# A change to a kernel

A Trainium2 kernel in raw Bass. Each change is traced through the code before it is run; then its result is given, and at the end why.

## The inputs

From the reference program:

~~~python
kernel_name = 'mk_conv_attn_hybrid_d4_conv_nchw512_r4_b388df'
~~~

The reference program's inputs, by name, type and shape:

~~~text
x: float32 [16, 128, 16, 16]
L0_conv_wq_r: float32 [128]
L0_conv_wv_r: float32 [64, 128]
L0_conv_w_up: float32 [128, 64]
L0_conv_wq_l: float32 [64, 128]
L0_conv_wv_l: float32 [64, 128]
L1_conv_W_fc: float32 [384, 128]
L1_conv_b_fc: float32 [384]
L1_conv_W_last: float32 [128, 128]
L1_conv_b_last: float32 [128]
L2_attn_Wq: float32 [128, 128]
L2_attn_Wk: float32 [128, 128]
L2_attn_Wv: float32 [128, 128]
L2_attn_Wo: float32 [128, 128]
L2_ffn_gate_weight: float32 [16, 128]
L2_ffn_w1: float32 [16, 512, 128]
L2_ffn_w2: float32 [16, 128, 512]
L3_attn_Wq: float32 [128, 128]
L3_attn_Wk: float32 [128, 128]
L3_attn_Wv: float32 [128, 128]
L3_attn_Wo: float32 [128, 128]
L3_attn_bo: float32 [128]
L3_ffn_Ws: float32 [128, 8]
L3_ffn_bs: float32 [8]
L3_ffn_W1: float32 [8, 128, 512]
L3_ffn_b1: float32 [8, 512]
L3_ffn_W2: float32 [8, 512, 128]
L3_ffn_b2: float32 [8, 128]
~~~

## The kernel

This version passes the check below. Parts that the changes do not touch are left out, as marked.

~~~python
import concourse.bass as bass
from concourse import mybir
from contextlib import ExitStack, contextmanager
FP32 = mybir.dt.float32
FP32R = mybir.dt.float32r
BF16 = mybir.dt.bfloat16
INT32 = mybir.dt.int32
UINT32 = mybir.dt.uint32
ALU = mybir.AluOpType
ACT = mybir.ActivationFunctionType
AX = mybir.AxisListType
C = 128
IMAGES, N = 16, 256
TOKENS = IMAGES * N
TILES = TOKENS // 128
H, D = 8, 16
# ... lines 17 to 19 left out
F = 512
FC = F // 128
E2, K2 = 16, 2
E3, K3 = 8, 1
GN_EPS, LN_EPS, LINEAR_EPS = 1e-5, 1e-5, 0.001
MASKED = -1e30
def slot_tiles(experts, taken):
# ... lines 27 to 47 stand in the diff
        count[0] += 1
        instruction.then_inc(sem, 1)
        engine.wait_ge(sem, count[0])
    return link
def spatial_gate(nc, x, x_in, w, xf, tokens, consts, ps):
    with stage(nc, "gate") as (sb, sem):
# ... lines 54 to 56 left out
        mean, dev, square, spread, rstd, peak, total, pooled, gate, summed, vw, halves = (
# ... lines 58 to 63 left out
        turned = sb("turned", [128, 3, 128])
# ... lines 65 to 99 left out
        with nc.Block() as block:
            @block.tensor
            def _(pe):
                for i, name in enumerate(("wv_r", "w_up", "wq_l")):
                    rows, cols = w[name].shape
# ... lines 105 to 131 left out
                nc.tensor.transpose(ps[0:C2, 4, 0:IMAGES], q_small[:], consts["ident"][0:IMAGES, 0:IMAGES])\
# ... lines 133 to 158 left out
            def _(act):
                act.wait_ge(var_ready, 1)
                nc.scalar.activation(square, dev, ACT.Sqrt).then_inc(std_ready, 1)
                for m in range(IMAGES // 2):
# ... lines 163 to 165 left out
                    for a in range(2):
                        b = 2 * m + a
                        last = nc.scalar.activation(prob[:, m % 2, a, :], ps[:, 1 + m % 2, a * N:(a + 1) * N], ACT.Exp,
                                                    bias=peak[:, b:b + 1], accum_out=total[:, b:b + 1])
                    last.then_inc(prob_ready, 1)
                act.wait_ge(small_on_pe, 2)
                nc.scalar.activation(gate, ps[:, 0, 32:32 + IMAGES], ACT.Sigmoid).then_inc(small_on_act, 1)
# ... lines 173 to 182 left out
                for m in range(IMAGES // 2 + 2):
                    if m + 1 < IMAGES // 2:
                        take_place(m + 1)
                    if 1 <= m <= IMAGES // 2:
                        act.wait_ge(out_ready, m)
                        nc.scalar.activation(xf[:, (2 * m - 2) * N:2 * m * N], out[:, (m - 1) % 2, :],
                                             ACT.Copy).then_inc(xf_ready, 1)
                    if m >= 2:
                        act.wait_ge(out_turned, m - 1)
                        nc.scalar.activation(tokens[:, 4 * m - 8:4 * m - 4, :].rearrange("p a c -> p (a c)"),
# ... lines 193 to 198 stand in the diff
                        pool.wait_ge(pooled_part, m - 1)
                    nc.gpsimd.tensor_tensor(weighted[:, m % 2], prob[:, m % 2], xn[:, 2 * m:2 * m + 2, :],
                                            ALU.mult).then_inc(weighted_ready, 1)
                for m in range(IMAGES // 2):
                    pool.wait_ge(gated_ready, m + 1)
                    if m >= 2:
                        pool.wait_ge(xf_ready, m - 1)
                        pool.wait_ge(out_turned, m - 1)
                    nc.gpsimd.tensor_tensor(out[:, m % 2, :], gated[:, m % 2].rearrange("p a n -> p (a n)"),
                                            x[:, 2 * m:2 * m + 2, :].rearrange("p b n -> p (b n)"),
                                            ALU.add).then_inc(out_ready, 1)
            @block.vector
            def _(dve):
# ... lines 212 to 215 left out
                nc.vector.tensor_copy(turned[:, 2, 0:C2], ps[:, 7, 256:256 + C2]).then_inc(weights_ready, 1)
                nc.vector.tensor_copy(wq_wide[:], w["wq_r"][:, 0:1].to_broadcast([128, 128])).then_inc(weights_ready, 1)
                for b in range(IMAGES):
                    if b % 4 == 0:
                        dve.wait_ge(x_in[b // 4], 16)
                    last = nc.vector.bn_stats(stats[:, b, :], x[:, b, :])
                last.then_inc(stats_ready, 1)
# ... lines 223 to 226 left out
                last = nc.vector.tensor_tensor(dev, even, odd, ALU.subtract)
                last.then_inc(mean_ready, 1)
# ... lines 229 to 238 left out
                nc.vector.tensor_tensor(spread, spread, square, ALU.add).then_inc(spread_ready, 1)
                dve.wait_ge(grouped, 2)
                nc.vector.tensor_scalar(dev, ps[:, 0, 0:IMAGES], 1.0 / N, GN_EPS, ALU.mult,
                                        ALU.add).then_inc(var_ready, 1)
                dve.wait_ge(std_ready, 1)
                link(nc.vector.reciprocal(rstd, square))
                for b in range(IMAGES):
                    nc.vector.tensor_scalar(xn[:, b, :], x[:, b, :], group_mean[:, b:b + 1], rstd[:, b:b + 1],
                                            ALU.subtract, ALU.mult).then_inc(xn_ready, 1)
# ... lines 248 to 296 left out
def attend(nc, xf, tokens, rows, table, weights, consts, q_bias, key_scales, v_bias, o_bias, pick, window_mask, gate,
           logits, ps):
    ident = consts["ident"]
# ... lines 300 to 303 left out
    COUNT = 2 * IMAGES
    SLOTS = 4 * COUNT
    SCORE, KEY_SCORE, PROJECT, HEADS, TURN, MISC = 0, 2, 4, 5, 6, 7
    with stage(nc, "attend") as (sb, sem):
# ... lines 308 to 371 left out
        def tiles(m):
            return (2 * (m % 2), 2 * (m % 2) + 1), m // 2
        with nc.Block() as block:
            @block.sync
            def _(sp):
                sp.wait_ge(zero_row_set, 1)
                sp.dma_start(table[0:1, :], zero_row[:]).then_inc(table_written, 16)
                for k in range(IMAGES):
                    sp.wait_ge(rows_ready, IMAGES + k + 1)
                    sp.dma_start(table[1 + N * k:1 + N * (k + 1), :].rearrange("(a p) c -> p a c", p=128),
                                 rows[:, 2 * k:2 * k + 2, :]).then_inc(table_written, 16)
                sp.wait_ge(table_written, 16 * (IMAGES + 1))
            @block.gpsimd
            def _(pool):
                nc.gpsimd.memset(zero_row[:], 0.0).then_inc(zero_row_set, 1)
                nc.gpsimd.memset(parts[:].bitcast(FP32), 0.0).then_inc(zeros_set, 1)
                nc.gpsimd.memset(vaug[:], 0.0).then_inc(zeros_set, 1)
# ... lines 389 to 394 stand in the diff
                                            o_bias[:, None, :].to_broadcast([128, 8, C]), ALU.add)\
                        .then_inc(bias_added, 1)
# ... lines 397 to 408 left out
                def normalise_rows(n):
# ... lines 410 to 415 left out
                    for a in range(2):
                        t = 2 * image(n) + a
                        last = nc.gpsimd.tensor_scalar(rows[:, t, :], tokens[:, t, :], spread[:, n % 2, a, 0:1],
                                                       rstd[:, n % 2, a:a + 1], ALU.subtract, ALU.mult)
                    last.then_inc(rows_ready, 1)
# ... lines 421 to 426 left out
            def _(pe):
# ... lines 428 to 450 left out
                def score_pairs(s):
# ... lines 452 to 462 left out
                    def by_query(i, piece):
                        n, m = s // 4, s % 4
                        groups, odd = tiles(m)
                        rows = slice(32 * groups[i], 32 * groups[i] + 32)
                        a, from_, width, at = piece
# ... lines 468 to 470 left out
                    def less_maximum(i, block):
                        n, m = t // 4, t % 4
                        groups, odd = tiles(m)
                        rows = slice(32 * groups[i], 32 * groups[i] + 32)
                        b, from_, width, at = block
# ... lines 476 to 675 left out
            def _(dve):
# ... lines 677 to 681 left out
                def take_values(n):
# ... lines 683 to 689 left out
                    for a in range(2):
                        out = vaug[:, n % 3, a, :, :, 0:16]
                        got = ps[:, PROJECT, a * 128:(a + 1) * 128].rearrange("p (r g d) -> p g r d", g=2, d=D)
                        if windowed(n):
                            last = nc.vector.tensor_copy(out, got)
                        else:
                            last = nc.vector.tensor_tensor(
                                out, got, v_bias[:].rearrange("p (r g d) -> p g r d", g=2, d=D), ALU.add)
                    last.then_inc(vaug_ready, 1)
                def maximum(s):
# ... lines 700 to 702 left out
                    last = nc.vector.tensor_reduce(out=negmax[:, s // 4 % 2, :, r:r + 2, odd].rearrange("p a r -> p r a"),
# ... lines 704 to 719 left out
                def normalise(n):
                    dve.wait_ge(heads_turned, n + 1)
                    turned = ps[:, TURN, :].rearrange("p (g a r d) -> p g a r d", g=2, a=2, r=4)
# ... lines 723 to 727 left out
                    for a in range(2):
                        nc.vector.tensor_tensor(
                            normed[:, a].rearrange("p (r g d) -> p g r d", g=2, d=D), turned[:, :, a, :, 0:16],
                            recip[:].rearrange("p (g a r) -> p g a r", g=2, a=2)[:, :, a, :, None]
                            .to_broadcast([128, 2, 4, 16]), ALU.mult).then_inc(normed_ready, 1)
                def add_out(n):
# ... lines 734 to 736 left out
                    at = tokens[:, 2 * image(n):2 * image(n) + 2, :]
                    nc.vector.tensor_tensor(at, at, ps[:, PROJECT, N:2 * N].rearrange("p (a c) -> p a c", a=2),
                                            ALU.add).then_inc(tokens_ready, 1)
                def measure_rows(n):
                    dve.wait_ge(tokens_ready, n + 1)
                    for a in range(2):
                        last = nc.vector.bn_stats(stats[:, n % 2, a, :], tokens[:, 2 * image(n) + a, :])
                    last.then_inc(stats_ready, 1)
# ... lines 745 to 747 left out
                    for a in range(2):
                        last = nc.vector.bn_aggr(spread[:, n % 2, a, :], stats[:, n % 2, a, :])
                    last.then_inc(spread_ready, 1)
# ... lines 751 to 757 left out
                for s in range(4 * (COUNT + 7)):
# ... lines 759 to 772 left out
                    if j == 3:
                        if runs(n + 1):
# ... lines 775 to 781 stand in the diff
    with stage(nc, "linear") as (sb, sem):
        full = sb("full", [128, 2, 2, N])
# ... lines 784 to 836 left out
            return 0 <= n < IMAGES
        SLOTS = range(-6, 2 * (IMAGES + 6))
# ... lines 839 to 844 stand in the diff
                                 rows[:, 2 * n:2 * n + 2, :]).then_inc(table_written, 16)
                sp.wait_ge(table_written, 16 * IMAGES)
            @block.gpsimd
            def _(pool):
                nc.gpsimd.memset(power[:], -0.5).then_inc(zeros_set, 1)
# ... lines 850 to 855 stand in the diff
                        .then_inc(added, 1)
                    pool.wait_ge(added, n + 1)
                    nc.gpsimd.tensor_tensor(out[:, n % 2], out[:, n % 2], power[:], ALU.pow).then_inc(done, 1)
                def add_bias(n):
                    pool.wait_ge(in_normed, n + 1)
                    at = tokens[:, 2 * n:2 * n + 2, :]
# ... lines 862 to 880 left out
            def _(pe):
# ... lines 882 to 1078 left out
            def _(dve):
# ... lines 1080 to 1130 left out
                def add_out(n):
# ... lines 1132 to 1134 left out
                    at = tokens[:, 2 * n:2 * n + 2, :]
# ... lines 1136 to 1160 left out
BODY = 8
# ... lines 1162 to 1171 left out
def take_turned(nc, act, xT, turned, up_done, xT_ready, ps, bank, s, r):
    act.wait_ge(turned, s + 1)
    if past(s, 4):
        act.wait_ge(up_done, s - 3)
    nc.scalar.activation(xT[:, r % 4, :], ps[:, bank + r % 2, 0:128], ACT.Copy).then_inc(xT_ready, 1)
def fetch_weights(nc, dve, weights, own, ring, tile_expert, used, own_ready, s, r):
    e = dve.value_load(tile_expert[0:1, bass.ds(s, 1)], min_val=0, max_val=weights.shape[1] - 1)
    if past(s, ring):
        dve.wait_ge(used, s - ring + 1)
# ... lines 1181 to 1188 left out
        mm = nc.tensor.matmul(ps[:, bank + r % 2, c * 128:(c + 1) * 128], own[:, r % ring, c * 128:(c + 1) * 128],
                              xT[:, r % 4, :], start=True, stop=True)
    mm.then_inc(up_done, 1)
def ordering(nc, sb, sem, experts, taken, tiles, given, bias, consts, tile_expert, source, ps, spare, weight,
             counts=None, tile_choice=None, target=None):
    CHUNK = 16
    CHUNKS = taken * TILES // CHUNK
    COUNT, TOTAL, INDEX = 0, 1, 6
# ... lines 1197 to 1200 left out
    logits = sb("logits", wide) if bias is not None else given
# ... lines 1202 to 1207 left out
    number16 = sb("number16", [128, 128], BF16)
# ... lines 1209 to 1213 left out
    place = sb("place", [128, taken, TILES])
    place_int = sb("place_int", [128, 3, taken, TILES], INT32)
    lane16 = sb("lane16", [128, taken, TILES], BF16)
    tile16 = sb("tile16", [128, taken, TILES], BF16)
    room, room_too = (kept.bitcast(BF16) for kept in spare)
# ... lines 1219 to 1225 stand in the diff
    own_expert = sb("own_expert", [128, 1])
    share = sb("share", [128, TILES])
    counts_cast = sem("counts_cast")
# ... lines 1229 to 1232 left out
    tile_hot_ready = sem("tile_hot_ready")
    own_numbers = sem("own_numbers")
    tile_numbers = sem("tile_numbers")
# ... lines 1236 to 1239 left out
    def over(ap, shape=None):
        return ap.to_broadcast(shape or wide)
    def cast_constants(pool):
        nc.gpsimd.tensor_tensor(before16[:], consts["before"][:], consts["ones"][:], ALU.subtract)
        nc.gpsimd.tensor_copy(ones16[:], consts["ones"][:])
        nc.gpsimd.tensor_copy(number16[:], consts["tile"][:])
# ... lines 1246 to 1258 stand in the diff
        flat = select[:].rearrange("p t e -> p e t")
        for bank, of in ((COUNT, before16), (TOTAL, ones16)):
            mm = nc.tensor.matmul(ps[:, bank, 0:TILES * experts].rearrange("p (e t) -> p e t", e=experts), of[:],
                                  flat, start=True, stop=True)
        mm.then_inc(counted, 1)
    def invert(pe):
        for q in range(CHUNKS):
# ... lines 1266 to 1273 stand in the diff
        act.wait_ge(gap_ready, 1)
        if taken == 2:
            nc.scalar.activation(first[:], first[:], ACT.Exp).then_inc(exp_ready, 1)
# ... lines 1277 to 1284 left out
    def choose(dve):
# ... lines 1286 to 1305 left out
        if taken == 2:
            nc.vector.tensor_tensor(select[:], chosen[0][:], chosen[1][:], ALU.add).then_inc(chosen_ready, 1)
# ... lines 1308 to 1311 left out
    def order(dve):
# ... lines 1313 to 1334 left out
        for q in range(CHUNKS):
            k, at = q // (TILES // CHUNK), q % (TILES // CHUNK) * CHUNK
# ... lines 1337 to 1340 left out
            nc.vector.tensor_tensor(tile_hot[:, q % 2], over(number16[:, None, 0:tiles], [128, CHUNK, tiles]),
                                    over(tile16[:, k, at:at + CHUNK, None], [128, CHUNK, tiles]), ALU.is_equal)\
                .then_inc(tile_hot_ready, 1)
# ... lines 1344 to 1350 stand in the diff
        link(dve, nc.vector.scalar_tensor_tensor(out=found[:, 1, :], in0=ps[:, INDEX, tiles:2 * tiles], scalar=128.0,
                                                 in1=found[:, 0, :], op0=ALU.mult, op1=ALU.add))
        nc.vector.tensor_copy(source[:], found[:, 1, :]).then_inc(source_ready, 1)
        if target is not None:
            link(dve, nc.vector.tensor_scalar(found[:, 0, :], found[:, 1, :], 0.0, 2.0 * TOKENS, ALU.is_equal,
                                              ALU.mult))
# ... lines 1357 to 1386 left out
def expert_sums(nc, table, spare, logits, w1_raw, w1T, arrived, tile_expert, weight, inverse, tile_choice, partial, consts,
                ps):
    RING = BODY
    with stage(nc, "sums") as (sb, sem):
# ... lines 1391 to 1397 left out
        turned, xT_ready, own_ready, up_done, hidden_ready, summed = (
            sem(n) for n in ("turned", "xT_ready", "own_ready", "up_done", "hidden_ready", "summed"))
        (cast_constants, number_tiles, count, invert, exponential, choose, order, weigh_choices,
         source_ready) = ordering(nc, sb, sem, E2, K2, S2, logits, None, consts, tile_expert, source, ps, spare, weight,
                                  inverse, tile_choice)
        TURN, UP, W1 = 0, 2, 2
        def inside(s):
            return not isinstance(s, int) or s < S2
        with nc.Block() as block:
# ... lines 1407 to 1413 stand in the diff
                        pool.wait_ge(turned, s - RING + 1)
                    nc.gpsimd.indirect_dma_start(
                        out=xs[:, s % RING, :], out_offset=None, in_=table[:, :],
                        in_offset=bass.IndirectOffsetOnAxis(ap=source[:, s:s + 1], axis=0))\
                        .then_inc(loaded[s % RING], 16)
            @block.tensor
            def _(pe):
                def turn_weights(experts):
                    for e in experts:
                        if e >= 4:
                            pe.wait_ge(w1_taken, e - 3)
                        for k in range(FC):
                            mm = nc.tensor.transpose(ps[:, W1 + e % 4, k * 128:(k + 1) * 128],
                                                     w1_raw[:, e * FC + k, :], consts["ident"][:])
                        mm.then_inc(w1_turned, 1)
                def turn(s, r):
                    pe.wait_ge(loaded[r], 2 * s + 16 - 2 * r)
                    if past(s, 2):
                        pe.wait_ge(xT_ready, s - 1)
                    nc.tensor.transpose(ps[:, TURN + r % 2, 0:128], xs[:, r, :], consts["ident"][:])\
                        .then_inc(turned, 1)
                pe.wait_ge(arrived, 32)
                turn_weights(range(8))
                count(pe)
                turn_weights(range(8, E2))
                invert(pe)
                pe.wait_ge(w1_taken, E2)
                turn(0, 0)
                turn(1, 1)
                def step(s, r):
                    if inside(s + 2):
                        turn(s + 2, (r + 2) % BODY)
                    multiply_up(nc, pe, own, 4, xT, own_ready, xT_ready, hidden_ready, up_done, ps, UP, s, r)
                slot_loop(pe, S2, step)
            @block.scalar
            def _(act):
                def take_weights(e):
                    act.wait_ge(w1_turned, e + 1)
                    nc.scalar.activation(w1T[:, e, :], ps[:, W1 + e % 4, :], ACT.Copy).then_inc(w1_taken, 1)
# ... lines 1453 to 1458 stand in the diff
                take(1, 1)
                def step(s, r):
                    if inside(s + 2):
                        take(s + 2, (r + 2) % BODY)
                    act.wait_ge(up_done, s + 1)
                    if past(s, 2):
                        act.wait_ge(summed, s - 1)
                    nc.scalar.activation(hidden[:, r % 2, :], ps[:, UP + r % 2, :], ACT.Silu).then_inc(hidden_ready, 1)
                slot_loop(act, S2, step)
            @block.vector
            def _(dve):
                def fetch(s, r):
                    fetch_weights(nc, dve, w1T, own, 4, tile_expert, up_done, own_ready, s, r)
                def total(s, r):
                    dve.wait_ge(hidden_ready, s + 1)
                    nc.vector.tensor_reduce(out=partial[:, bass.ds(s, 1), :].rearrange("p s c -> p (s c)"),
                                            in_=hidden[:, r % 2, :].rearrange("p (c n) -> p c n", c=FC),
                                            axis=AX.X, op=ALU.add).then_inc(summed, 1)
                choose(dve)
                order(dve)
                dve.wait_ge(w1_taken, E2)
                for s in range(3):
                    fetch(s, s)
                weigh_choices(dve)
                def step(s, r):
                    if inside(s + 3):
                        fetch(s + 3, (r + 3) % BODY)
                    if past(s, 1):
                        total(s - 1, (r - 1) % BODY)
                slot_loop(dve, S2, step)
                total(S2 - 1, BODY - 1)
def mix_means(nc, partial, tile_choice, w2, inverse, weight, tokens, consts, ps):
    PARTS = TILES * E2 // 128
    PER = 128 // E2
    with stage(nc, "mix") as (sb, sem):
# ... lines 1494 to 1498 left out
        partial_high, partial_low = sb("partial_high", [S2, F], FP32R), sb("partial_low", [S2, F], FP32R)
        choice = sb("choice", [S2, E2], FP32R)
        partial_turned, high_ready, low_ready, summed, product_done = (
            sem(n) for n in ("partial_turned", "high_ready", "low_ready", "summed", "product_done"))
        turned, weightT_ready, means_ready, means_turned, spread_ready, mixed, added, chained = (
# ... lines 1504 to 1509 stand in the diff
                    mm = nc.tensor.transpose(ps[:, 0, g * 128:(g + 1) * 128],
                                             weight[:, g * PER:(g + 1) * PER, :].rearrange("p t e -> p (t e)"),
                                             consts["ident"][:])
                mm.then_inc(turned, 1)
                for c in range(FC):
                    mm = nc.tensor.transpose(ps[0:S2, 1, c * 128:(c + 1) * 128], partial[:, :, c], consts["ident"][:])
# ... lines 1516 to 1527 left out
                nc.tensor.transpose(ps[:, 1, 0:128], means[:].rearrange("p j e -> p (j e)"),
                                    consts["ident"][:]).then_inc(means_turned, 1)
                pe.wait_ge(spread_ready, 1)
                flat = spread[:].rearrange("p j c -> p (j c)")
                for g in range(PARTS):
                    for a in range(2):
                        i = 2 * g + a
                        if i >= 4:
                            pe.wait_ge(added, i - 3)
# ... lines 1537 to 1539 left out
            def _(act):
                act.wait_ge(turned, 1)
                nc.scalar.activation(weightT[:].rearrange("p g t -> p (g t)"), ps[:, 0, :],
                                     ACT.Copy).then_inc(weightT_ready, 1)
                act.wait_ge(partial_turned, 1)
                nc.scalar.activation(partial_high[:], ps[0:S2, 1, :], ACT.Copy).then_inc(high_ready, 1)
            @block.vector
            def _(dve):
                link = link_on(dve, chained)
                dve.wait_ge(partial_turned, 1)
                nc.vector.tensor_copy(choice[:], tile_choice[0:S2, :]).then_inc(low_ready, 1)
                dve.wait_ge(high_ready, 1)
                nc.vector.tensor_tensor(partial_low[:], ps[0:S2, 1, :], partial_high[:].bitcast(FP32),
                                        ALU.subtract).then_inc(low_ready, 1)
                for e in range(E2):
                    dve.wait_ge(summed, e + 1)
                    if e >= 1:
                        dve.wait_ge(product_done, e)
                    nc.vector.scalar_tensor_tensor(out=product[:], in0=ps[:, 2 + e % 6, :], scalar=inverse[:, e:e + 1],
                                                   in1=w2[:, e, :], op0=ALU.mult, op1=ALU.mult,
                                                   accum_out=means[:, 0, e:e + 1]).then_inc(product_done, 1)
                dve.wait_ge(product_done, E2)
                nc.vector.tensor_copy(means[:, 1:PER, :], means[:, 0:1, :].to_broadcast([128, PER - 1, E2]))\
                    .then_inc(means_ready, 1)
                dve.wait_ge(means_turned, 1)
                link(nc.vector.tensor_copy(meansT[:], ps[:, 1, 0:128]))
                for j in range(PER):
                    last = nc.vector.tensor_scalar(spread[:, j, :], meansT[:], consts["part"][:, j:j + 1], None,
                                                   ALU.mult)
                last.then_inc(spread_ready, 1)
                for i in range(2 * PARTS):
                    dve.wait_ge(mixed, i + 1)
                    at = tokens[:, 4 * i:4 * i + 4, :]
# ... lines 1573 to 1579 stand in the diff
        target = sb("target", [128, S3], UINT32)
        xs = sb("xs", [128, BODY, C])
        xT = sb("xT", [128, 4, 128])
        own = sb("own", [128, BODY, experts.shape[2]])
        at_w2, at_b1, at_b2 = F, F + FC * C, F + FC * C + FC
        before = sb("before", [128, 2, F])
        hidden = sb("hidden", [128, 4, F])
        y = sb("y", [128, BODY, C])
        loaded = [sem(f"loaded{r}") for r in range(BODY)]
        stored = [sem(f"stored{r}") for r in range(BODY)]
        bias_turned, bias_ready = sem("bias_turned"), sem("bias_ready")
        turned, xT_ready, own_ready, up_done, before_ready, hidden_ready, down_done, y_ready = (
            sem(n) for n in ("turned", "xT_ready", "own_ready", "up_done", "before_ready", "hidden_ready",
                             "down_done", "y_ready"))
# ... lines 1594 to 1600 stand in the diff
            @block.gpsimd
            def _(pool):
                def gather(s):
                    if s >= BODY:
                        pool.wait_ge(turned, s - BODY + 1)
                    nc.gpsimd.indirect_dma_start(
                        out=xs[:, s % BODY, :], out_offset=None, in_=table[:, :],
# ... lines 1608 to 1614 stand in the diff
                for s in range(S3):
                    if s + AHEAD < S3:
                        gather(s + AHEAD)
                    pool.wait_ge(y_ready, s + 1)
                    nc.gpsimd.indirect_dma_start(
# ... lines 1620 to 1627 stand in the diff
                    pe.wait_ge(loaded[r], 2 * s + 16 - 2 * r)
                    if past(s, 2):
                        pe.wait_ge(xT_ready, s - 1)
                    nc.tensor.transpose(ps[:, TURN + r % 2, 0:128], xs[:, r, :], consts["ident"][:])\
                        .then_inc(turned, 1)
# ... lines 1633 to 1641 left out
                pe.wait_ge(arrived, 16 * (FC + 3))
                nc.tensor.transpose(ps[:, BIAS, 0:E3 * FC], b1_rows[:], consts["ident"][0:E3 * FC, 0:E3 * FC])\
# ... lines 1644 to 1648 left out
                def step(s, r):
                    if inside(s + 2):
                        turn(s + 2, (r + 2) % BODY)
                    multiply_up(nc, pe, own, BODY, xT, own_ready, xT_ready, before_ready, up_done, ps, UP, s, r)
                    if past(s, 2):
                        down(s - 2, (r - 2) % BODY)
# ... lines 1655 to 1665 stand in the diff
                    if inside(s + 2):
                        take(s + 2, (r + 2) % BODY)
                    act.wait_ge(before_ready, s + 1)
                    if past(s, 4):
# ... lines 1670 to 1675 stand in the diff
                    fetch_weights(nc, dve, experts, own, BODY, tile_expert, y_ready, own_ready, s, r)
                def finish(s, r):
                    dve.wait_ge(down_done, s + 1)
                    if past(s, BODY):
                        dve.wait_ge(stored[r], 2 * s - 2 * r)
                    nc.vector.tensor_tensor(y[:, r, :], ps[:, DOWN + r % 2, 0:C],
                                            own[:, r, at_b2:at_b2 + C], ALU.add).then_inc(y_ready, 1)
# ... lines 1683 to 1692 left out
                def step(s, r):
# ... lines 1694 to 1698 left out
                    nc.vector.tensor_tensor(before[:, r % 2, :].rearrange("p (c n) -> p c n", c=FC),
                                            ps[:, UP + r % 2, :].rearrange("p (c n) -> p c n", c=FC),
                                            own[:, r, at_b1:at_b2, None]
                                            .to_broadcast([128, FC, 128]), ALU.add).then_inc(before_ready, 1)
                    if past(s, 2):
                        finish(s - 2, (r - 2) % BODY)
# ... lines 1705 to 1752 stand in the diff
    with ExitStack() as ctx:
        def sb(name, shape, dt=FP32, into=ctx):
            return into.enter_context(nc.sbuf_tensor(name, shape, dt))
        def sem(name):
            return ctx.enter_context(nc.semaphore(name))
        ps = ctx.enter_context(nc.psum_tensor("ps", [128, 8, 512], FP32))
        tokens = sb("tokens", [128, TILES, C])
        xf = sb("xf", [128, TOKENS])
        rows = sb("rows", [128, TILES, C])
        spare = (xf[:], rows[:].rearrange("p t c -> p (t c)"))
        const_all = sb("const_all", [128, sum(width for width in CONSTS.values())])
        consts, at = {}, 0
# ... lines 1765 to 1769 left out
        key_scale = sb("key_scale", [128, 2, 4])
# ... lines 1771 to 1779 left out
        o_bias = sb("o_bias", [128, 2, C])
        gate2 = sb("gate2", [C, E2])
        logits2 = sb("logits2", [128, TILES, E2])
        logits3 = sb("logits3", [128, TILES, E3])
        gate3 = sb("gate3", [C, E3])
# ... lines 1785 to 1789 left out
        weight3 = sb("weight3", [128, TILES])
        inverse = sb("inverse", [128, E2])
        table = nc.dram_tensor("table", (1 + TOKENS, C), FP32, kind="Internal").ap()
        outputs = nc.dram_tensor("outputs", (TOKENS, C), FP32, kind="Internal").ap()
# ... lines 1794 to 1796 left out
        last_in = sem("last_in")
# ... lines 1798 to 1803 left out
        with ExitStack() as prep:
# ... lines 1805 to 1815 left out
            turned, copied, biased = sem("turned"), sem("copied"), sem("biased")
            with nc.Block() as block:
                @block.sync
                def _(sp):
# ... lines 1820 to 1848 left out
                def _(pe):
                    pe.wait_ge(consts_in, 16 * (1 + len(first)))
                    pe.wait_ge(raw_in, 16 * 17)
                    for t in range(3):
                        nc.tensor.transpose(ps[:, 0, t * 128:(t + 1) * 128], raw_fc[:, t, :], consts["ident"][:])
                    for i in range(4):
                        nc.tensor.transpose(ps[:, 1, i * 128:(i + 1) * 128], raw[:, i, :], consts["ident"][:])
                    nc.tensor.transpose(ps[:, 2, 0:128], raw[:, 4, :], consts["ident"][:])
                    nc.tensor.transpose(ps[:, 3, 0:E2], raw_gate[:], consts["ident"][0:E2, 0:E2]).then_inc(turned, 1)
                    pe.wait_ge(biased, 1)
                    for g in range(2):
                        nc.tensor.matmul(ps[:, 4, g:g + 1], wide_bias[:, g * 128:(g + 1) * 128],
                                         consts["ones"][0:1, 0:1], start=True, stop=True)
                    mm = nc.tensor.matmul(ps[:, 5, 0:128], consts["ones"][0:1, 0:128],
                                          fc_bias[:].rearrange("o (h t d) -> o t h d", h=H, t=3)[:, 2],
                                          start=True, stop=True)
                    mm.then_inc(turned, 1)
                @block.vector
                def _(dve):
                    dve.wait_ge(turned, 1)
# ... lines 1869 to 1879 left out
                    scale = float(D) ** -0.5
# ... lines 1881 to 1890 left out
                    dve.wait_ge(turned, 2)
# ... lines 1892 to 1895 left out
        ident = consts["ident"]
        weights = [{"qk": wqk[i], "v": wv[i], "o": wo[i]} for i in range(3)]
# ... lines 1898 to 1901 left out
        with ExitStack() as turning:
            w1T = sb("w1T", [128, E2, F], into=turning)
            expert_sums(nc, table, spare, logits2, w1_raw, w1T, experts_in, tile_expert, weight2, inverse,
                        tile_choice, partial, consts, ps)
            mix_means(nc, partial, tile_choice, w2, inverse, weight2, tokens, consts, ps)
# ... lines 1907 to 1929 stand in the diff
    row, column = np.arange(128)[:, None], np.arange(N)[None]
    by_query = [row + 128 * i - column for i in range(2)]
# ... lines 1932 to 1950 left out
def kernel(**inputs):
# ... lines 1952 to 1964 left out
    result = run_bass_kernel_spmd(nc, [arrays], core_ids=[0])
    return result.results[0]["out"]
~~~

## The check

Each version is built for the chip and then run in the instruction-level simulator with its race detector on. The run must end, and the outputs must be finite and agree with the reference within bounds. A version can fail by a data race, a semaphore race, a deadlock, NaN or inf, wrong values, a read of memory that it has not written, or a refusal by the build. The simulator fills memory that was never written with NaN and refuses most reads of bytes that still belong to an earlier tile.

## Change 1, to the kernel above

~~~diff
--- before.py
+++ after.py
@@ -27,21 +27,28 @@
     most = (TOKENS * taken + experts * 127) // 128
     return most + -most % 8
 S2, S3 = slot_tiles(E2, K2), slot_tiles(E3, K3)
+class Signals:
+    def __init__(self):
+        self.held = ExitStack()
+        self.used = []
+    def retire(self, held, used):
+        self.held.close()
+        self.held, self.used = held, used
+    def clear(self, pool):
+        for s in self.used:
+            pool.sem_clear(s)
+signals = Signals()
 @contextmanager
 def stage(nc, name):
-    taken = []
+    held, used = ExitStack(), []
     with ExitStack() as ctx:
         def sb(n, shape, dt=FP32):
             return ctx.enter_context(nc.sbuf_tensor(f"{name}_{n}", shape, dt))
         def sem(n):
-            taken.append(ctx.enter_context(nc.semaphore(f"{name}_{n}")))
-            return taken[-1]
+            used.append(held.enter_context(nc.semaphore(f"{name}_{n}")))
+            return used[-1]
         yield sb, sem
-        with nc.Block() as block:
-            @block.gpsimd
-            def _(pool):
-                for s in taken:
-                    pool.sem_clear(s)
+    signals.retire(held, used)
 def link_on(engine, sem):
     count = [0]
     def link(instruction):
@@ -193,6 +200,7 @@
                                              ps[:, 5 + m % 2, :], ACT.Copy).then_inc(tokens_ready, 1)
             @block.gpsimd
             def _(pool):
+                signals.clear(pool)
                 for m in range(IMAGES // 2):
                     pool.wait_ge(prob_ready, m + 1)
                     if m >= 2:
@@ -389,6 +397,7 @@
                 pool.wait_ge(zeros_set, 2)
                 nc.gpsimd.memset(vaug[:, :, :, :, :, 16:17], 1.0).then_inc(zeros_set, 1)
                 nc.gpsimd.memset(power[:], -0.5).then_inc(zeros_set, 1)
+                signals.clear(pool)
                 pool.wait_ge(zeros_set, 4)
                 for t in range(0, TILES, 8):
                     nc.gpsimd.tensor_tensor(tokens[:, t:t + 8, :], tokens[:, t:t + 8, :],
@@ -775,7 +784,7 @@
                             take_odd(n + 1)
                         if runs(n - 6) and windowed(n - 6):
                             take_logits(n - 6)
-def attend_linear(nc, xf, tokens, rows, table, w, consts, parity, o_bias, gate, logits, ps):
+def attend_linear(nc, xf, tokens, rows, table, load_experts, w, consts, parity, o_bias, gate, logits, ps):
     ident = consts["ident"]
     BLOCKS = [(0, 0, 256, 0), (1, 128, 128, 256)]
     SCORE, PROJECT, HEADS, TURN, MISC = 0, 4, 5, 6, 7
@@ -839,6 +848,7 @@
         with nc.Block() as block:
             @block.sync
             def _(sp):
+                load_experts(sp)
                 for n in range(IMAGES):
                     sp.wait_ge(rows_ready, n + 1)
                     sp.dma_start(table[1 + N * n:1 + N * (n + 1), :].rearrange("(a p) c -> p a c", p=128),
@@ -850,6 +860,7 @@
                 nc.gpsimd.memset(vaug[:], 0.0).then_inc(zeros_set, 1)
                 pool.wait_ge(zeros_set, 2)
                 nc.gpsimd.memset(vaug[:, :, :, :, :, 16:17], 1.0).then_inc(zeros_set, 1)
+                signals.clear(pool)
                 def root(n, from_, out, measured, added, done):
                     pool.wait_ge(measured, n + 1)
                     nc.gpsimd.tensor_scalar(out[:, n % 2], from_[:, n % 2, :, 1], LN_EPS, None, ALU.add)\
@@ -1219,7 +1230,7 @@
     lanes, tile_rows = 2 * CHUNK * 128, 2 * CHUNK * tiles
     lane_hot = room[:, 0:lanes].rearrange("p (i t n) -> p i t n", i=2, t=CHUNK)
     tile_hot = room[:, lanes:lanes + tile_rows].rearrange("p (i t n) -> p i t n", i=2, t=CHUNK)
-    numbers = room_too[:, 0:2 * tile_rows].rearrange("p (i t a n) -> p i t a n", i=2, t=CHUNK, a=2)
+    numbers = room_too[:, 0:2 * tile_rows].rearrange("p (i a t n) -> p i a t n", i=2, a=2, t=CHUNK)
     found = sb("found", [128, 2, tiles])
     past = spare[1][:, tile_rows:tile_rows + tiles * experts].rearrange("p (s e) -> p s e", e=experts)
     expert_of = sb("expert_of", [128, tiles])
@@ -1246,13 +1257,14 @@
         nc.gpsimd.memset(restart[:], 1.0).then_inc(counts_cast, 1)
         pool.wait_ge(counts_cast, 1)
         nc.gpsimd.memset(restart[:].rearrange("p (e t) -> p e t", e=experts)[:, :, 0:1], 0.0).then_inc(counts_cast, 1)
-    def number_tiles(pool):
+    def number_tiles(act):
         for q in range(CHUNKS):
             at = q % (TILES // CHUNK) * CHUNK
-            pool.wait_ge(tile_hot_ready, q + 1)
-            nc.gpsimd.tensor_tensor(numbers[:, q % 2, :, 1, :], tile_hot[:, q % 2],
-                                    over(number16[:, at:at + CHUNK, None], [128, CHUNK, tiles]), ALU.mult)\
-                .then_inc(tile_numbers, 1)
+            act.wait_ge(tile_hot_ready, q + 1)
+            for j in range(CHUNK):
+                last = nc.scalar.activation(numbers[:, q % 2, 1, j, :], tile_hot[:, q % 2, j, :], ACT.Copy,
+                                            scale=float(at + j))
+            last.then_inc(tile_numbers, 1)
     def count(pe):
         pe.wait_ge(counts_cast, 2)
         pe.wait_ge(chosen_ready, 1)
@@ -1266,8 +1278,8 @@
             pe.wait_ge(own_numbers, q + 1)
             pe.wait_ge(tile_numbers, q + 1)
             for j in range(CHUNK):
-                mm = nc.tensor.matmul(ps[:, INDEX, 0:2 * tiles], lane_hot[:, q % 2, j, :],
-                                      numbers[:, q % 2, j].rearrange("p a s -> p (a s)"),
+                mm = nc.tensor.matmul(ps[:, INDEX, 0:2 * tiles].rearrange("p (a s) -> p a s", a=2),
+                                      lane_hot[:, q % 2, j, :], numbers[:, q % 2, :, j, :],
                                       start=q == 0 and j == 0, stop=q == CHUNKS - 1 and j == CHUNK - 1)
             mm.then_inc(inverted, 1)
     def exponential(act):
@@ -1344,7 +1356,7 @@
             nc.vector.tensor_tensor(lane_hot[:, q % 2], over(number16[:, None, :], [128, CHUNK, 128]),
                                     over(lane16[:, k, at:at + CHUNK, None], [128, CHUNK, 128]), ALU.is_equal)
             dve.wait_ge(tile_hot_ready, q + 1)
-            nc.vector.tensor_scalar(numbers[:, q % 2, :, 0, :], tile_hot[:, q % 2], consts["next"][:, 0:1], None,
+            nc.vector.tensor_scalar(numbers[:, q % 2, 0], tile_hot[:, q % 2], consts["next"][:, 0:1], None,
                                     ALU.mult).then_inc(own_numbers, 1)
         dve.wait_ge(inverted, CHUNKS)
         link(dve, nc.vector.tensor_copy(found[:, 0, :], ps[:, INDEX, 0:tiles]))
@@ -1407,7 +1419,7 @@
             @block.gpsimd
             def _(pool):
                 cast_constants(pool)
-                number_tiles(pool)
+                signals.clear(pool)
                 pool.wait_ge(source_ready, 1)
                 for s in range(S2):
                     if s >= RING:
@@ -1453,6 +1465,7 @@
                 for e in range(E2):
                     take_weights(e)
                 exponential(act)
+                number_tiles(act)
                 def take(s, r):
                     take_turned(nc, act, xT, turned, up_done, xT_ready, ps, TURN, s, r)
                 take(0, 0)
@@ -1504,6 +1517,9 @@
             sem(n) for n in ("turned", "weightT_ready", "means_ready", "means_turned", "spread_ready", "mixed",
                              "added", "chained"))
         with nc.Block() as block:
+            @block.gpsimd
+            def _(pool):
+                signals.clear(pool)
             @block.tensor
             def _(pe):
                 for g in range(PARTS):
@@ -1573,7 +1589,7 @@
                     nc.vector.tensor_tensor(at, at, ps[:, 2 + i % 4, :].rearrange("p (t c) -> p t c", c=C),
                                             ALU.add).then_inc(added, 1)
 def expert_outputs(nc, table, spare, logits, logits_bias, outputs, tile_expert, weight, experts, b1_rows, arrived,
-                   consts, ps):
+                   tokens, gathered, out_dram, consts, ps):
     AHEAD = 6
     with stage(nc, "expert") as (sb, sem):
         source = sb("source", [128, S3], UINT32)
@@ -1594,7 +1610,10 @@
         (cast_constants, number_tiles, count, invert, exponential, choose, order, weigh_choices,
          source_ready) = ordering(nc, sb, sem, E3, K3, S3, logits, logits_bias, consts, tile_expert, source, ps, spare,
                                   weight, target=target)
-        TURN, UP, DOWN, BIAS = 0, 2, 4, 7
+        TURN, UP, DOWN, BIAS, LAST = 0, 2, 4, 7, 6
+        result = sb("result", [128, 4, 512])
+        read_back = [sem(f"read_back{g}") for g in range(8)]
+        added, last_turned, taken, written = (sem(n) for n in ("added", "last_turned", "taken", "written"))
         def inside(s):
             return not isinstance(s, int) or s < S3
         with nc.Block() as block:
@@ -1608,7 +1627,7 @@
                         in_offset=bass.IndirectOffsetOnAxis(ap=source[:, s:s + 1], axis=0))\
                         .then_inc(loaded[s % BODY], 16)
                 cast_constants(pool)
-                number_tiles(pool)
+                signals.clear(pool)
                 pool.wait_ge(source_ready, 1)
                 for s in range(AHEAD):
                     gather(s)
@@ -1620,8 +1639,19 @@
                         out=outputs[:, :], out_offset=bass.IndirectOffsetOnAxis(ap=target[:, s:s + 1], axis=0),
                         in_=y[:, s % BODY, :], in_offset=None, bounds_check=TOKENS - 1,
                         oob_is_err=False).then_inc(stored[s % BODY], 16)
+            @block.sync
+            def _(sp):
                 for r in range(BODY):
-                    pool.wait_ge(stored[r], 16 * S3 // BODY)
+                    sp.wait_ge(stored[r], 16 * S3 // BODY)
+                for g in range(8):
+                    sp.dma_start(gathered[:, 4 * g:4 * g + 4, :],
+                                 outputs[512 * g:512 * g + 512, :].rearrange("(a p) c -> p a c", p=128))\
+                        .then_inc(read_back[g], 16)
+                for g in range(8):
+                    sp.wait_ge(taken, g + 1)
+                    sp.dma_start(out_dram[2 * g:2 * g + 2].rearrange("b c h w -> c b (h w)"),
+                                 result[:, g % 4, :].rearrange("p (b n) -> p b n", b=2)).then_inc(written, 16)
+                sp.wait_ge(written, 16 * 8)
             @block.tensor
             def _(pe):
                 def turn(s, r):
@@ -1655,11 +1685,20 @@
                 slot_loop(pe, S3, step)
                 down(S3 - 2, BODY - 2)
                 down(S3 - 1, BODY - 1)
+                for g in range(8):
+                    pe.wait_ge(added, g + 1)
+                    if g >= 2:
+                        pe.wait_ge(taken, g - 1)
+                    for a in range(4):
+                        mm = nc.tensor.transpose(ps[:, LAST + g % 2, a * 128:(a + 1) * 128], tokens[:, 4 * g + a, :],
+                                                 consts["ident"][:])
+                    mm.then_inc(last_turned, 1)
             @block.scalar
             def _(act):
                 def take(s, r):
                     take_turned(nc, act, xT, turned, up_done, xT_ready, ps, TURN, s, r)
                 exponential(act)
+                number_tiles(act)
                 take(0, 0)
                 take(1, 1)
                 def step(s, r):
@@ -1670,6 +1709,11 @@
                         act.wait_ge(down_done, s - 3)
                     nc.scalar.activation(hidden[:, r % 4, :], before[:, r % 2, :], ACT.Gelu).then_inc(hidden_ready, 1)
                 slot_loop(act, S3, step)
+                for g in range(8):
+                    act.wait_ge(last_turned, g + 1)
+                    if g >= 4:
+                        act.wait_ge(written, 16 * (g - 3))
+                    nc.scalar.activation(result[:, g % 4, :], ps[:, LAST + g % 2, :], ACT.Copy).then_inc(taken, 1)
             @block.vector
             def _(dve):
                 def fetch(s, r):
@@ -1705,48 +1749,13 @@
                 slot_loop(dve, S3, step)
                 finish(S3 - 2, BODY - 2)
                 finish(S3 - 1, BODY - 1)
-def add_outputs(nc, outputs, weight, tokens, gathered, out_dram, consts, ps):
-    with stage(nc, "last") as (sb, sem):
-        result = sb("result", [128, 8, 512])
-        arrived = [sem(f"arrived{g}") for g in range(8)]
-        scaled, added, turned, taken, stored = (sem(n) for n in ("scaled", "added", "turned", "taken", "stored"))
-        with nc.Block() as block:
-            @block.vector
-            def _(dve):
                 for g in range(8):
-                    at = slice(4 * g, 4 * g + 4)
-                    dve.wait_ge(arrived[g], 16)
-                    nc.vector.tensor_tensor(gathered[:, at, :], gathered[:, at, :],
-                                            weight[:, at, None].to_broadcast([128, 4, C]), ALU.mult).then_inc(scaled, 1)
-                    dve.wait_ge(scaled, g + 1)
-                    nc.vector.tensor_tensor(tokens[:, at, :], tokens[:, at, :], gathered[:, at, :],
-                                            ALU.add).then_inc(added, 1)
-            @block.tensor
-            def _(pe):
-                for g in range(8):
-                    pe.wait_ge(added, g + 1)
-                    if g >= 2:
-                        pe.wait_ge(taken, g - 1)
-                    for a in range(4):
-                        mm = nc.tensor.transpose(ps[:, g % 2, a * 128:(a + 1) * 128], tokens[:, 4 * g + a, :],
-                                                 consts["ident"][:])
-                    mm.then_inc(turned, 1)
-            @block.scalar
-            def _(act):
-                for g in range(8):
-                    act.wait_ge(turned, g + 1)
-                    nc.scalar.activation(result[:, g, :], ps[:, g % 2, :], ACT.Copy).then_inc(taken, 1)
-            @block.sync
-            def _(sp):
-                for g in range(8):
-                    sp.dma_start(gathered[:, 4 * g:4 * g + 4, :],
-                                 outputs[512 * g:512 * g + 512, :].rearrange("(a p) c -> p a c", p=128))\
-                        .then_inc(arrived[g], 16)
-                for g in range(8):
-                    sp.wait_ge(taken, g + 1)
-                    sp.dma_start(out_dram[2 * g:2 * g + 2].rearrange("b c h w -> c b (h w)"),
-                                 result[:, g, :].rearrange("p (b n) -> p b n", b=2)).then_inc(stored, 16)
-                sp.wait_ge(stored, 16 * 8)
+                    dve.wait_ge(read_back[g], 16)
+                    for t in range(4 * g, 4 * g + 4):
+                        last = nc.vector.scalar_tensor_tensor(out=tokens[:, t, :], in0=gathered[:, t, :],
+                                                              scalar=weight[:, t:t + 1], in1=tokens[:, t, :],
+                                                              op0=ALU.mult, op1=ALU.add)
+                    last.then_inc(added, 1)
 CONSTS = {"ident": 128, "group": 128, "before": 128, "ones": 128, "index": E2, "row": 1, "next": 1,
           "tile": 128, "part": 128 // E2}
 def build(nc, a, out):
@@ -1907,23 +1916,20 @@
         experts2.close()
         experts3 = sb("experts3", [128, E3, F + FC * C + FC + C])
         b1_rows = sb("b1_rows", [E3 * FC, 128])
-        with nc.Block() as block:
-            @block.sync
-            def _(sp):
-                sp.dma_start(experts3[:, :, 0:F], a["L3_ffn_W1"].rearrange("e d f -> d e f")).then_inc(last_in, 16)
-                for k in range(FC):
-                    at = F + k * C
-                    sp.dma_start(experts3[:, :, at:at + C],
-                                 a["L3_ffn_W2"][:, k * 128:(k + 1) * 128, :].rearrange("e p d -> p e d"))\
-                        .then_inc(last_in, 16)
-                sp.dma_start(b1_rows[:], a["L3_ffn_b1"].rearrange("e (k p) -> (e k) p", p=128)).then_inc(last_in, 16)
-                sp.dma_start(experts3[:, :, F + FC * C + FC:],
-                             a["L3_ffn_b2"].rearrange("(o e) n -> o e n", o=1).to_broadcast([128, E3, C]))\
+        def load_experts(sp):
+            sp.dma_start(experts3[:, :, 0:F], a["L3_ffn_W1"].rearrange("e d f -> d e f")).then_inc(last_in, 16)
+            for k in range(FC):
+                at = F + k * C
+                sp.dma_start(experts3[:, :, at:at + C],
+                             a["L3_ffn_W2"][:, k * 128:(k + 1) * 128, :].rearrange("e p d -> p e d"))\
                     .then_inc(last_in, 16)
-        attend_linear(nc, xf, tokens, rows, table, weights[2], consts, key_scale[:, 1], o_bias[:, 1, :], gate3, logits3, ps)
+            sp.dma_start(b1_rows[:], a["L3_ffn_b1"].rearrange("e (k p) -> (e k) p", p=128)).then_inc(last_in, 16)
+            sp.dma_start(experts3[:, :, F + FC * C + FC:],
+                         a["L3_ffn_b2"].rearrange("(o e) n -> o e n", o=1).to_broadcast([128, E3, C]))\
+                .then_inc(last_in, 16)
+        attend_linear(nc, xf, tokens, rows, table, load_experts, weights[2], consts, key_scale[:, 1], o_bias[:, 1, :], gate3, logits3, ps)
         expert_outputs(nc, table, spare, logits3, gate3_bias, outputs, tile_expert[:, 0:S3], weight3, experts3, b1_rows,
-                       last_in, consts, ps)
-        add_outputs(nc, outputs, weight3, tokens, rows, out, consts, ps)
+                       last_in, tokens, rows, out, consts, ps)
 def constants():
     import numpy as np
     p = np.arange(128)[:, None]
~~~

### Trace

1. The diff, hunk by hunk.
   - `stage`: semaphores are held into the next stage; `signals.retire` closes the older set. The clearing Block goes.
   - `signals.clear(pool)` is added in gate, attend, linear, sums, mix (new gpsimd block) and expert.
   - `attend_linear`: SP issues `load_experts`, formerly a separate Block; semaphore `last_in`.
   - `ordering`: `numbers` changes from (i t a n) to (i a t n). `number_tiles` moves from Pool to ACT. The `invert` matmul views and the DVE write follow the new layout.
   - `expert_outputs`: the wait on `stored` moves to SP. `read_back[g]`, `added`, `last_turned`, `taken`, `written`, `result` [128, 4, 512] and banks 6 and 7 are new.
   - `add_outputs` is removed; its `result` had 8 slots and its DVE loop two instructions per group.

2. Can a semaphore be cleared while its stage still uses it? In sums, `signals.used` holds the attend set, because `retire` ran at the end of attend after its Block ended. The sums names live in a separate `used` list, and the attend handles are released only when sums retires. New names therefore cannot get numbers that are being cleared. In gate the list is empty on a single build. Two stages' names stay below the 256 on the core, of which some are reserved, as far as the printed lists go. The expert set is never cleared, but nothing waits on it afterwards. This closes.

3. `load_experts`: 1 + FC + 1 + 1 = 7 DMAs give 112, and PE waits for `16 * (FC + 3)` = 112. The memory reuses that of `experts2`, whose last readers are in mix, and mix's Block has ended. The old Block did not wait for completion either, so no wait leaves with it. Closed.

4. `numbers`: q%2 is i, a has 2, t has 16, and n is `tiles`. The size is 2·2·16·tiles = `2 * tile_rows` bf16 elements, or `tile_rows` fp32 words, which is exactly where `past` starts. For q=0, j=0 the moving operand is `numbers[:, 0, :, 0, :]`, [128, 2, tiles], and the output is [128, 2, tiles] in bank 6. Columns 0 to tiles-1 get a=0 (the `next` product) and the rest get a=1. The DVE reads `ps[:, INDEX, tiles:2 * tiles]` times 128 plus `found[:, 0]`, which matches. Partitions stay in dim 0.

5. ACT `number_tiles`: q=0 scales rows 0..15 by 0..15, q=1 by 16..31, and q=2 by 0..15 again, all exact in bf16. The Trainium skill's ScalarE page gives `func(scale * in + bias)` for ACTIVATE. The last of 16 carries the increment, and that page's companion calls the queue strict FIFO. PE waits for both `own_numbers` and `tile_numbers` before the matmuls, so the writes are ordered. The wait before a slot is reused is in lines left out of `order`.

6. Does ACT's new position create a cycle? In sums ACT takes 16 weights, then runs `exponential`, then `number_tiles`. PE turns weights 8..15 before `invert`, and those need only `w1_taken`, which ACT gives first. `exponential` needs `gap_ready`. If that is raised in `choose` there is no cycle; if in `weigh_choices`, there is one. The raising line is left out, so it proves no fault.

7. Expert tail, outputs: S3 = (4096 + 1016) // 128 = 39, padded to 40. Each `stored[r]` ends at 16·40/8 = 80, and SP waits for 80 on all eight. The reads of `outputs` then follow every scatter. `gathered` is `rows`, whose `numbers` and `past` uses precede `y_ready`, hence `stored`, hence SP. Each `read_back[g]` has one DMA and a wait of 16.

8. DVE tail: `tokens` and `gathered` slices are [128, C] fp32 in SBUF and `weight[:, t:t + 1]` is a [P, 1] scalar, all legal. `weight` was written by the DVE before the slots; `read_back` follows the last `y_ready`, so that write is finished.

9. PSUM tail: g=0 uses bank 6 and g=1 bank 7. Bank 6 was INDEX, read by the DVE long before `added` reaches 1. Bank 7 was BIAS; its copy precedes use of the biases by the experts. For g=2 PE waits `taken` >= 1, for g=7 `taken` >= 6, so ACT has read the same bank two groups earlier. Closed.

10. `result` has four slots and eight groups. SP, for each g, waits `taken` >= g+1 and issues `result[:, g % 4, :]` to `out_dram`, `.then_inc(written, 16)`. It never waits between the DMAs for `written`. ACT, at g=4, executes `act.wait_ge(written, 16 * (g - 3))`, that is `written` >= 16, then overwrites slot 0. Is 16 a proof that DMA 0 is done?

11. By hand: ACT fills slots 0 to 3 with no wait on `written`, so `taken` reaches 4 and SP can have DMAs 0, 1, 2 and 3 all in flight. Each adds 16, up to 64 in all. The count 16 can be made of DMA 1's completions, or of 10 from DMA 0 and 6 from DMA 1. The Trainium skill's DMA page says that completion is not FIFO per issuing engine and that two DMAs in flight sharing one semaphore let a wait pass before the first has landed; it asks for one semaphore per in-flight slot. At g=5 the wait is 32 with DMAs 1, 2 and 3 possibly open; at g=7 it is 64, with a fifth DMA possibly open.

12. Could something else order it? PE's g=4 transposes wait for `added` and `taken`, never for a store. `last_turned` gives nothing about DMA 0. SP's only wait on `written` is the total, 128, at the end. The rest of the code keeps to per-slot semaphores where it waits midway (`loaded[r]`, `stored[r]`, `read_back[g]`), and to a total elsewhere (`table_written`). The removed version had eight `result` slots and needed no such wait.

13. Weighing: the ambiguous wait on `written` is present in the program on every schedule. Its consequence, ACT overwriting slot 0 under a store that is still reading, is a data race behind the same wait. The wait itself is met first, so a semaphore race is forecast. The unseen `gap_ready` line is a lesser risk, and a simulator that took same-queue DMAs as ordered would let the version through.

Verdict before the run: it fails with a semaphore race (chance of passing: 21 in 100).

### Result

The version failed with a semaphore race.

~~~text
SemaphoreRace: Activation (I-12911) waits for semaphore $155 expert_written >= 16, which can be met by SP (I-12143) (incremented it to 16) and also by SP (I-12149) (incremented it to 64): on hardware the wait may pass after either.
~~~

## Trying a fix

Steps 10 and 11 found this fault. The wait on `expert_written` >= 16 is ACT's at g=4. I-12143 reaches 16 as DMA 0; I-12149 reaches 64, evidently DMA 3. A repair needs one completion semaphore for each `result` slot, with SP's final wait covering all four.

~~~diff
--- before.py
+++ after.py
@@ -1614,5 +1614,6 @@
         result = sb("result", [128, 4, 512])
         read_back = [sem(f"read_back{g}") for g in range(8)]
-        added, last_turned, taken, written = (sem(n) for n in ("added", "last_turned", "taken", "written"))
+        added, last_turned, taken = (sem(n) for n in ("added", "last_turned", "taken"))
+        written = [sem(f"written{r}") for r in range(4)]
         def inside(s):
             return not isinstance(s, int) or s < S3
@@ -1651,6 +1652,7 @@
                     sp.wait_ge(taken, g + 1)
                     sp.dma_start(out_dram[2 * g:2 * g + 2].rearrange("b c h w -> c b (h w)"),
-                                 result[:, g % 4, :].rearrange("p (b n) -> p b n", b=2)).then_inc(written, 16)
-                sp.wait_ge(written, 16 * 8)
+                                 result[:, g % 4, :].rearrange("p (b n) -> p b n", b=2)).then_inc(written[g % 4], 16)
+                for r in range(4):
+                    sp.wait_ge(written[r], 16 * 2)
             @block.tensor
             def _(pe):
@@ -1713,5 +1715,5 @@
                     act.wait_ge(last_turned, g + 1)
                     if g >= 4:
-                        act.wait_ge(written, 16 * (g - 3))
+                        act.wait_ge(written[g % 4], 16)
                     nc.scalar.activation(result[:, g % 4, :], ps[:, LAST + g % 2, :], ACT.Copy).then_inc(taken, 1)
             @block.vector
~~~

Each `written[r]` counts stores r and r + 4. The second is issued only after ACT has met its wait for 16 and raised `taken` to r + 5, so no later store can supply the first count. SP then waits for 32 on each of the four. The patch adds three semaphores. The main remaining risk is a second fault in the moved tail or the delayed clears, hidden by the first. Chance of passing: 86 in 100.

The patched version passed the check.

The run confirms that one semaphore per slot closes the race, and that no second fault stopped the simulator; the patched version was not run on a chip. The patch cures the fault. It is not the only repair, though the try says that one "needs" a semaphore per slot: SP could keep the single `written` and wait for all earlier stores before it issues the next, which would give up the overlap between stores. Under the patch each wait of ACT asks only for the store that last read its slot, so the four-slot `result` and the overlap of ACT with other stores stay. The moved tail and the delayed clears were not tested alone. No other printed place needs mending.

## Why change 1 failed

The rule that decides the case is in the message, and the Trainium skill's DMA page supports it: completion is not FIFO per issuing engine, and a wait for some of the stores in flight together on one semaphore can pass before those have landed, since a store that the wait does not count can fill its count. Here store 1 is ordered neither after ACT's wait for 16 nor after the increments of store 0. Before the change the removed `result` had eight slots for eight groups, so ACT reused none and needed no wait on a store.

By that page a chip is exposed too: ACT could overwrite slot 0 while its store still reads it, putting a later group's data in the output.

The trace in hindsight. The forecast was right, decided by steps 10 and 11. Step 11 undercounts in two places.

- "DMAs 1, 2 and 3 possibly open" at g=5: `taken` can be 5 there, so DMA 4 may be open as well.
- "with a fifth DMA possibly open" at g=7: `taken` can be 7, so DMAs 4, 5 and 6 may all be open.

Step 11 also lets the count 16 be made of DMA 1's completions alone. On a chip these 128-partition stores from SP use the same 16 engines, and by the DMA page each engine's increment lands after its earlier writes, DMA 0's increment among them. The exposed case is the mixed one that the step gives next, such as 10 from DMA 0 and 6 from DMA 1.

Step 6 rested on the left-out line that raises `gap_ready`; the patched version keeps ACT's order, so no such cycle stopped the simulator. Step 6 also says that weights 8..15 "need only `w1_taken`", but PE reaches them only after `count(pe)`, which waits for `counts_cast` and `chosen_ready`. Step 5 credits the strict FIFO to a companion of the ScalarE page; the skill's TensorE and PSUM pages say it. Step 5 left the slot reuse in `order` to left-out lines, and step 3 took the last readers of `experts2` without a printed line. The patched version keeps those parts too, which settles them for the check only.

To carry over. When a change adds a midway wait on a semaphore that several DMAs raise, as for the reused slots of a smaller buffer, look for increments that the wait does not count. Each must be ordered after the wait, or after the increments that the wait counts. If one is ordered after neither, a multiple of 16 does not tell which DMA is done.
